# Windowed attention with relative position bias and a gated expert feed-forward

A Trainium2 kernel in raw Bass, and a series of changes to it. Each change is traced through the code, then its result is given.

The sync engine issues most of the loads, the tensor engine writes projections, scores and expert products into eight PSUM banks, and the scalar and vector engines drain those banks into SBUF while the pool engine builds constants and small statistics. Every bank has a `bank_filled` and a `bank_drained` semaphore, and `filled(...)`, `drained(...)` and `begin(...)` look up the count that belongs to each use of a bank. The main loops run over a step index `t`, with attention groups `j` of four window pairs and, from `LAG` on, expert steps `u`. Many buffers share SBUF bytes through cursors such as `tm_at` and `late`, so both reuse and data flow rest on explicit semaphore waits. Float32r products use a high half copied by one engine and a low half subtracted by another, as with `X2` and `XS`.

## The inputs

The reference program's inputs, by name, type and shape:

~~~text
x: float32 [2, 32, 32, 64]
L0_conv_W_prep: float32 [64, 1280]
L0_conv_b_prep: float32 [1280]
L0_conv_intrinsic: float32 [8, 15, 15, 65]
L0_conv_W_fin: float32 [256, 64]
L0_conv_b_fin: float32 [64]
L0_ffn_Wr: float32 [64, 8]
L0_ffn_br: float32 [8]
L0_ffn_ln_g: float32 [8, 64]
L0_ffn_ln_b: float32 [8, 64]
L0_ffn_W1: float32 [8, 64, 256]
L0_ffn_b1: float32 [8, 256]
L0_ffn_W2: float32 [8, 256, 64]
L0_ffn_b2: float32 [8, 64]
~~~

## The kernel

This version passes the check below. Parts that the changes do not touch are left out, as marked.

~~~python
from contextlib import ExitStack
import concourse.bass as bass
from concourse import mybir
F32 = mybir.dt.float32
F32R = mybir.dt.float32r
I32 = mybir.dt.int32
BF16 = mybir.dt.bfloat16
ALU = mybir.AluOpType
ACT = mybir.ActivationFunctionType
AX = mybir.AxisListType
P = 128
C = 64
NH, HD = 8, 32
WH = 8
WT = WH * WH
NW = 32
NPAIR = NW // 2
NG = NPAIR // 4
TOK = NW * WT
SIDE = 2 * WH - 1
NREL = SIDE * SIDE
NE, HID = 8, 256
EPS_C, EPS_T, EPS_S = 1e-6, 1e-5, 1e-5
QN, Q, K_, KM, V = range(5)
LAG = 16
KINDS = [QN, QN, KM, KM, Q, Q]
def make_plan():
    plan = [(("b1",), 3, 1)] + [(("xt", j), (0, 1, 2, 7)[j], 1) for j in range(NG)]
    def prep(c, n):
        return [(("bd", c, n), 4 + n, 1 if c else 2)]
# ... lines 31 to 89 left out
def metaformer_kernel(nc, x, W_prep, b_prep, rel, rel0, W_fin, b_fin, Wr, br, ln_g, ln_b, W1, b1,
# ... lines 91 to 104 left out
    with ExitStack() as ctx:
        sem = lambda name: ctx.enter_context(nc.semaphore(name))
        bank_filled = [sem(f"bank{b}_filled") for b in range(8)]
        bank_drained = [sem(f"bank{b}_drained") for b in range(8)]
        PS = [ctx.enter_context(nc.psum_tensor(f"PS{b}", [P, 512], F32)) for b in range(8)]
        def filled(*use):
            return bank_filled[at_fill[use][0]], at_fill[use][1]
        def drained(*use):
            return bank_drained[at_drain[use][0]], at_drain[use][1]
        base = 16640
        arena = ctx.enter_context(nc.sbuf_tensor("arena", [P, (229344 - base - 512) // 4], F32))
        cursor = [base]
        def sb(name, shape, dt=F32, at=None):
            size = 2 if dt == BF16 else 4
            for n in shape[1:]:
                size *= n
            size = -(-size // 32) * 32
            where = at if at is not None else cursor
            t = nc.alloc_sbuf_tensor_at(name, shape, dt, offset=where[0])
            where[0] += size
            return t
        XR = sb("XR", [P, NPAIR, C])
        W2s = sb("W2s", [P, 16, C])
        KT = sb("KT", [P, 2, TOK])
        XC = sb("XC", [P, TOK], F32R)
        WVH = sb("WVH", [P, 256], F32R)
        WVL = sb("WVL", [P, 256], F32R)
        WF = sb("WF", [P, 2, C])
        IDN = sb("IDN", [P, P])
        IDB = sb("IDB", [P, P], BF16)
        ONES2 = sb("ONES2", [P, 32])
        SEL = sb("SEL", [24, 4, P], BF16)
        TRI = sb("TRI", [P, NE, NE], BF16)
        BP = sb("BP", [P, 10])
# ... lines 139 to 141 left out
        LNG = sb("LNG", [P, NE])
        BRB = sb("BRB", [P, NE])
        WRs = sb("WRs", [P, NE])
        WRR = sb("WRR", [P, 2, NE], F32R)
        MV = sb("MV", [P, NPAIR, 2])
        RZ = sb("RZ", [P, 3, NG, 4])
        NHALF = sb("NHALF", [P, 32])
        BNS = sb("BNS", [P, 4, 6])
        tn_at = [cursor[0]]
        TN = sb("TN", [P, NPAIR, 4, 2, WT])
        tm_at = [cursor[0]]
        TM = sb("TM", [P, P, WT])
        bd_at = [[cursor[0]], [cursor[0] + 32768]]
        BD = [sb(f"BD{n}", [P, 2, 4, 1024]) for n in range(2)]
        region = cursor[0]
        XN = sb("XN", [P, NPAIR, 2, C], at=tm_at)
        CEN = sb("CEN", [P, P], at=tm_at)
        LNB = sb("LNB", [C, NE], at=tm_at)
        BFB = sb("BFB", [P, C], at=tm_at)
        RB = sb("RB", [NH, NREL], at=tm_at)
        EB = sb("EB", [NH, WH, SIDE, WH], at=tm_at)
        RS = sb("RS", [P, NPAIR], at=tm_at)
        VE = sb("VE", [P, NPAIR], at=tm_at)
        RA = sb("RA", [P, NPAIR], at=tm_at)
        NB = sb("NB", [P, NPAIR], at=tm_at)
        WS = sb("WS", [P, 1280], at=tm_at)
        REL = sb("REL", [P, 2, 2, NREL], at=tm_at)
        PN = sb("PN", [P, 2, WH, SIDE, WH], at=tm_at)
        W1E = sb("W1E", [C, NE * HID], at=tn_at)
        r_at = [region]
        WHI = sb("WHI", [P, 1024], F32R, at=r_at)
        WLO = sb("WLO", [P, 1024], F32R, at=r_at)
        XS = sb("XS", [P, NW, WT], F32R, at=r_at)
        ab_at = [r_at[0]]
        PM = sb("PM", [P, 2, WH, SIDE, WH], at=r_at)
        BI = sb("BI", [P, 4, WT], at=r_at)
        STG = [sb(f"STG{n}", [P, 2, 1024], at=r_at) for n in range(2)]
        late = [region]
        OR = sb("OR", [P, 8, 4, 2, HD + 1], at=late)
        ON = sb("ON", [P, 4, 2, 4, HD], at=late)
        ONT = sb("ONT", [P, 4, 2, P], at=late)
        VA = sb("VA", [P, 4, 4, 2], at=late)
        VB = sb("VB", [P, 4, 4, 2], at=late)
        RSC = sb("RSC", [P, 4, 4, 2], at=late)
        PX = sb("PX", [P, 4, NE], at=late)
        M1 = sb("M1", [P, 4], at=late)
        WARM = sb("WARM", [P, 1], at=tm_at)
        AR = sb("AR", [P, 4, NE], at=late)
        G3 = sb("G3", [P, 4, 3, NE], BF16, at=late)
        ab_at[0] = max(ab_at[0], late[0])
        SR = [sb(f"SR{n}", [P, 512], at=ab_at) for n in range(3)]
        SQ = [sb(f"SQ{n}", [P, 512], at=ab_at) for n in range(2)]
        BV = [sb(f"BV{n}", [P, NH, 2, HD + 1], at=ab_at) for n in range(3)]
        rest = [ab_at[0]]
        SSB = sb("SSB", [P, 512], at=rest)
        LG = sb("LG", [P, 4, NE], at=rest)
        PR = sb("PR", [P, 4, NE], at=rest)
        Z = sb("Z", [P, 4, C], at=rest)
        Z2 = sb("Z2", [P, 4, 2, C], at=rest)
        CG = sb("CG", [P, 4, NE, NE], at=rest)
        CE = sb("CE", [P, 4, NE, NE], BF16, at=rest)
# ... lines 203 to 207 left out
        GT = sb("GT", [24, TOK], BF16, at=bd_at[0])
        HR = [sb(f"HR{n}", [P, 512], at=bd_at[1]) for n in range(4)]
        GB = [sb(f"GB{n}", [P, 512], at=bd_at[1]) for n in range(2)]
        AC = [sb(f"AC{n}", [P, 512], at=bd_at[1]) for n in range(2)]
        GM = sb("GM", [P, 512], at=bd_at[1])
        scratch = nc.dram_tensor("bias_rows", [NH, WH, SIDE * WH], F32).ap()
        x_in = [sem(f"x_in{j}") for j in range(NG)]
        wprep_in = sem("wprep_in")
        w1e_in = sem("w1e_in")
        lnb_in = sem("lnb_in")
        b1_in = sem("b1_in")
        reln_in = sem("reln_in")
        relm_in = sem("relm_in")
        rel0_in = sem("rel0_in")
        small_in = sem("small_in")
        bias_out = sem("bias_out")
        bias_in = sem("bias_in")
        w1r_in = sem("w1r_in")
        result_out = sem("result_out")
# ... lines 227 to 265 left out
        def moved(c):
            return bd_in[c % 2], 4 * 16 * ((c + 1) // 2)
        block = ctx.enter_context(nc.Block())
        @block.sync
        def _(sp):
            for j in range(NG):
                sp.dma_start(XR[:, 4 * j:4 * j + 4, :], x[:, 4 * j:4 * j + 4, :]).then_inc(x_in[j], 16)
            sp.dma_start(W1E[:, :].rearrange("p (e h) -> p e h", e=NE), W1).then_inc(w1e_in, 16)
            sp.dma_start(REL[:, 0, :, :], rel[:, 0, :, :]).then_inc(reln_in, 16)
            sp.dma_start(WS[0:C, :], W_prep).then_inc(wprep_in, 16)
            sp.dma_start(WS[C:P, :], W_prep).then_inc(wprep_in, 16)
            sp.dma_start(B1[:, :], b1).then_inc(b1_in, 16)
            sp.dma_start(REL[:, 1, :, :], rel[:, 1, :, :]).then_inc(relm_in, 16)
            for dst, src in ((BP[:, :], b_prep),
                             (B2[:, :], b2), (LNG[0:C, :], ln_g), (LNG[C:P, :], ln_g),
                             (BFB[:, :], b_fin.partition_broadcast(P)),
                             (BRB[:, :], br.partition_broadcast(P)), (WRs[0:C, :], Wr), (WRs[C:P, :], Wr),
                             (WF[:, :, :], W_fin), (W2s[:, :, :], W2)):
                sp.dma_start(dst, src).then_inc(small_in, 16)
            for c in range(1, 6):
                for n in range(4):
                    sp.wait_ge(*drained("bd", c, n))
                if c == 1:
                    sp.wait_ge(bd_zeroed, 2)
                else:
                    sp.wait_ge(*filled("t", 8 * (c - 2) + 7))
                for h in range(4):
                    r = slice(HD * h, HD * h + HD)
                    sp.dma_start(BD[c % 2][r, :, h, :], STG[c % 2][r, :, :]).then_inc(bd_in[c % 2], 16)
                if c == 1:
                    sp.wait_ge(bias_rows, 1)
                    sp.dma_start(scratch, EB[:, :, :, :].rearrange("h j r c -> h j (r c)")).then_inc(bias_out, 16)
                    sp.wait_ge(bias_out, 16)
                    for g in range(2):
                        for oy in range(WH):
                            lo = (WH - 1 - oy) * WH
                            src = scratch[4 * g:4 * g + 4, :, lo:lo + WT].rearrange("h j i -> j h i")
                            r0 = g * C + oy * WH
                            sp.dma_start(BI[r0:r0 + WH, :, :], src).then_inc(bias_in, 16)
            sp.wait_ge(*filled("score", NPAIR // 2 - 1))
            for half in range(2):
                if half:
                    sp.wait_ge(w1l_ready, 4)
                for d in range(2):
                    sp.dma_start(W1R[d * C:d * C + C, :, :], W1[:, 4 * half:4 * half + 4, :]).then_inc(w1r_in, 16)
            for j in range(NG):
                sp.wait_ge(*drained("out", j))
                sp.dma_start(out[:, 4 * j:4 * j + 4, :], XR[:, 4 * j:4 * j + 4, :]).then_inc(result_out, 16)
            sp.wait_ge(result_out, 16 * NG)
        N_SMALL = 10
        NDVE = 3
        @block.gpsimd
        def _(pool):
            n = [0]
            def step(ins):
                n[0] += 1
                ins.then_inc(pool_step, 1)
                pool.wait_ge(pool_step, n[0])
            pool.dma_start(LNB[:, :], ln_b).then_inc(lnb_in, 16)
            pool.dma_start(RB[:, :], rel0).then_inc(rel0_in, 16)
            step(pool.memset(IDN[:, :], 0.0))
            pool.affine_select(out=IDN[:, :], in_=IDN[:, :], compare_op=ALU.not_equal, fill=1.0, base=0,
# ... lines 328 to 334 left out
            nc.gpsimd.tensor_tensor(WLO[:, :], WS[:, 0:V * 256], WHI[:, :].bitcast(F32),
                                    ALU.subtract).then_inc(wlo_ready, 1)
            pool.wait_ge(wlo_ready, 1)
            pool.memset(BD[1][:, :, :, :], 0.0).then_inc(bd_zeroed, 1)
            step(pool.memset(CEN[:, :], 0.0))
            step(pool.memset(CEN[0:C, 0:C], -1.0 / WT))
            step(pool.memset(CEN[C:P, C:P], -1.0 / WT))
            pool.wait_ge(consts_ready, 1)
            pool.tensor_tensor(CEN[:, :], CEN[:, :], IDN[:, :], ALU.add).then_inc(consts_ready, 1)
            pool.wait_ge(relm_in, 16)
            for ij in range(WH):
                src = REL[:, 1, :, :].rearrange("p g (r c) -> p g r c", c=SIDE)
                pool.tensor_copy(PM[:, :, ij, :, :], src[:, :, :, WH - 1 - ij:2 * WH - 1 - ij]).then_inc(pm_ready, 1)
            pool.wait_ge(small_in, 16 * N_SMALL)
            pool.wait_ge(xn_ready, NDVE)
            pool.wait_ge(xn2_ready, NG - NDVE)
# ... lines 351 to 362 left out
            step(pool.affine_select(out=TRI[:, :, :], in_=TRI[:, :, :], compare_op=ALU.is_gt, fill=0.0, base=0,
                                    pattern=[[1, NE], [-1, NE]], channel_multiplier=0))
            pool.tensor_copy(IDB[:, :], IDN[:, :]).then_inc(consts_ready, 1)
            pool.wait_ge(*filled("t", 31))
            pool.wait_ge(*moved(4))
# ... lines 368 to 374 left out
            G = nc.gpsimd
            for t in range(NPAIR + 12):
                j, r = divmod(t - 6, 4)
                if r == 0 and 0 <= j < NG:
                    pool.wait_ge(*drained("st", j))
                    vb = VB[:, :, :, :].rearrange("p q h g -> p (q h g)")
                    step(G.tensor_scalar(vb, vb, 0.0, 1.0 / (WT - 1), ALU.max, ALU.mult))
# ... lines 382 to 387 left out
                if r == 0 and 0 <= j < NG:
# ... lines 389 to 399 left out
                    pool.wait_ge(rz_ready, 3 * j + 2)
                    G.tensor_tensor(work, work, r2, ALU.mult).then_inc(rz_ready, 1)
                    pool.wait_ge(rz_ready, 3 * j + 3)
        @block.tensor
        def _(pe):
            def begin(*use):
                bank, count = before[use]
                if count:
                    pe.wait_ge(bank_drained[bank], count)
                return PS[bank]
            def end(ins, *use):
                ins.then_inc(bank_filled[at_fill[use][0]], 1)
            def shift_bias(experts):
                for e in experts:
                    for c in range(2):
                        m = nc.tensor.matmul(PS[3][:, 2 * e + c:2 * e + c + 1],
                                             W1E[:, e * HID + c * P:e * HID + c * P + P],
                                             LNB[:, e:e + 1], start=True, stop=True)
                return m
# ... lines 419 to 432 left out
            def centred(j):
                if j == 0:
                    pe.wait_ge(consts_ready, 2)
                ps = begin("xc", j)
                for n in range(4):
                    m = nc.tensor.matmul(ps[:, n * P:n * P + P],
                                         XN[:, 4 * j + n, :, :].rearrange("p d c -> p (d c)"), CEN[:, :],
                                         start=True, stop=True)
                end(m, "xc", j)
            def keys(g, s):
                ps = begin("k", g, s)
                end(project(ps, K_, g, XS[:, 8 * s:8 * s + 8, :]), "k", g, s)
            def project(ps, kind, g, moving):
                col = kind * 256 + g * P
                nc.tensor.matmul(ps[:, :], WHI[:, col:col + P], moving, start=True, stop=False)
                return nc.tensor.matmul(ps[:, :], WLO[:, col:col + P], moving, start=False, stop=True)
            pe.wait_ge(whi_ready, 1)
            pe.wait_ge(wlo_ready, 1)
            def prep(c, n):
                g, s = divmod(n, 2)
                half = c % 2
                if KINDS[c] == Q:
                    w0 = 16 * half + 8 * s
                    moving = XS[:, w0:w0 + 8, :]
                else:
                    moving = XS[:, 16 * s:16 * s + 16, 32 * half:32 * half + 32]
                ps = begin("bd", c, n)
                end(project(ps, KINDS[c], g, moving), "bd", c, n)
# ... lines 461 to 501 left out
            def values(t):
                ps = begin("v", t)
                nc.tensor.matmul(ps[:, 0:256], XC[:, t * P:t * P + P], WVH[:, :], start=True, stop=False)
                end(nc.tensor.matmul(ps[:, 0:256], XC[:, t * P:t * P + P], WVL[:, :], start=False, stop=True), "v", t)
# ... lines 506 to 526 left out
            def weighted(t):
                pe.wait_ge(*drained("score", t))
                pe.wait_ge(*drained("v", t))
                ps = begin("o", t)
                for h in range(4):
                    for g in range(2):
                        dst = ps[g * C:g * C + C, h * 66:h * 66 + 66]
                        m = nc.tensor.matmul(dst, SR[t % 3][:, (2 * h + g) * C:(2 * h + g) * C + C],
                                             BV[t % 3][:, 4 * g + h, :, :].rearrange("p w d -> p (w d)"),
                                             start=True, stop=True)
                end(m, "o", t)
            def squares(t):
                q = t % 4
                pe.wait_ge(sq_ready, t + 1)
                last = q == 3
                ps = begin("ss", t // 4) if last else begin("ss part", t)
                m = nc.tensor.matmul(ps[32 * q:32 * q + 32, :], ONES2[:, :], SQ[t % 2][:, :], start=True, stop=True)
                m.then_inc(bank_filled[4] if last else sq_used, 1)
            def hidden(n):
                u, r = divmod(n, 4)
                j, ep = divmod(u, 4)
                c, d = divmod(r, 2)
                col = (2 * ep + d) * HID + c * P
                ps = begin("h", n)
                nc.tensor.matmul(ps[:, :], W1H[:, col:col + P], X2[:, j * 512:j * 512 + 512], start=True, stop=False)
                end(nc.tensor.matmul(ps[:, :], W1L[:, col:col + P], X2[:, j * 512:j * 512 + 512],
                                     start=False, stop=True), "h", n)
            def down(u, c):
                ep = u % 4
                pe.wait_ge(*drained("h", 4 * u + 2 * c))
                pe.wait_ge(*drained("h", 4 * u + 2 * c + 1))
                ps = begin("e part", u) if c == 0 else PS[before[("e", u)][0]]
                for d in range(2):
                    m = nc.tensor.matmul(ps[d * C:d * C + C, :], W2s[:, 2 * (2 * ep + d) + c, :],
                                         HR[(2 * c + d) % 4][:, :], start=(c == 0), stop=(c == 1),
                                         skip_group_check=True)
                m.then_inc(down_done if c == 0 else bank_filled[before[("e", u)][0]], 1)
            for t in range(LAG + 4 * NG + 2):
                for use, _, _ in pe_steps(t):
                    kind, a = use[0], use[1]
                    if kind == "v":
                        if a == 0:
                            pe.wait_ge(wvh_ready, 1)
                            pe.wait_ge(wvl_ready, 1)
                            pe.wait_ge(*drained("xc", NG - 1))
                        values(a)
                    elif kind == "score":
# ... lines 574 to 584 left out
                    elif kind == "st":
                        pe.wait_ge(*drained("ss", a))
                        ps = begin("st", a)
                        for h in range(4):
# ... lines 589 to 600 left out
                    elif kind == "y":
                        if a == 0:
                            pe.wait_ge(small_in, 16 * N_SMALL)
                        pe.wait_ge(*drained("on", a, 1))
                        ps = begin("y", a)
                        for q in range(4):
# ... lines 607 to 610 left out
                    elif kind == "lg":
                        if a == 0:
                            pe.wait_ge(wrr_ready, 1)
                        pe.wait_ge(*drained("x2", a))
                        ps = begin("lg", a)
                        for q in range(4):
# ... lines 617 to 635 left out
                    elif kind == "gb":
                        if a % 4 == 0:
                            pe.wait_ge(*drained("gt", a // 4))
                        ps = begin("gb", a)
                        end(nc.tensor.matmul(ps[:, :], SEL[:, a % 4, :], GT[:, (a // 4) * 512:(a // 4) * 512 + 512],
                                             start=True, stop=True), "gb", a)
                    elif kind == "h":
                        if a == 0:
                            pe.wait_ge(w1h_ready, NE)
                            pe.wait_ge(w1l_ready, NE)
                        if a % 16 == 0:
                            pe.wait_ge(*drained("x2", a // 16))
                        hidden(a)
                    elif kind == "e part":
                        down(a, 0)
                    elif kind == "e":
                        down(a, 1)
                    elif kind == "out":
                        pe.wait_ge(gate_done, 3 * a + 3)
                        ps = begin("out", a)
                        for q in range(4):
                            m = nc.tensor.transpose(ps[:, q * P:q * P + P], AC[a % 2][:, q * P:q * P + P], IDN[:, :])
                        end(m, "out", a)
        def weight_steps(t):
            return {9: (0, 1), 10: (2, 3), 13: (4, 5), 14: (6, 7)}.get(t, ())
        def twice(x):
            return x.unsqueeze(1).to_broadcast([P, 2, C])
        def token_order(c, dst):
            return dst if KINDS[c] == Q else dst.rearrange("p (o w) -> p w o", w=NW)
        def spread_first(engine, add, heads):
            engine.wait_ge(bd_zeroed, 1)
            engine.wait_ge(half_zeroed, 1)
            for part in range(2):
                tokens = slice(16 * part, 16 * part + 16)
                for n in (0, 2, 1, 3):
                    g, s = divmod(n, 2)
                    if part == 0:
                        engine.wait_ge(*filled("bd", 0, n))
                    for h in heads:
                        r = slice(HD * h, HD * h + HD)
                        dst = token_order(0, BD[0][r, g, h, :])[:, 16 * s:16 * s + 16, tokens]
                        last = add(dst, PS[4 + n][r, :].rearrange("p (w o) -> p w o", w=16)[:, :, tokens],
                                   BP[r, 2 * KINDS[0] + g:2 * KINDS[0] + g + 1])
                    if part:
                        last.then_inc(bank_drained[4 + n], 1)
                    elif n == 3:
                        last.then_inc(half_spread, 1)
        def stage(engine, add, c, n):
            g, s = divmod(n, 2)
            if c >= 3:
                engine.wait_ge(*moved(c - 2))
            engine.wait_ge(*filled("bd", c, n))
            bias = BP[:, 2 * KINDS[c] + g:2 * KINDS[c] + g + 1]
            if KINDS[c] == Q:
                last = add(STG[c % 2][:, g, 512 * s:512 * s + 512], PS[4 + n][:, :], bias)
            else:
                last = add(token_order(c, STG[c % 2][:, g, :])[:, 16 * s:16 * s + 16, :],
                           PS[4 + n][:, :].rearrange("p (w o) -> p w o", w=16), bias)
            last.then_inc(bank_drained[4 + n], 1)
        def move_tn(engine, copy, tile, g):
            o0 = 4 * tile
            engine.wait_ge(*filled("t", tile))
            for w in range(2):
                src = PS[tile % 4][g * C:g * C + C, :].rearrange("p (o h t w) -> p w o h t", o=4, h=4, w=2)[:, w]
                last = copy(TN[w * C:w * C + C, :, :, g, o0:o0 + 4].rearrange("p t h o -> p o h t"), src)
            last.then_inc(bank_drained[tile % 4], 1)
        @block.scalar
        def _(act):
            A = nc.scalar.activation
            def act_spread(dst, src, bias):
                return A(dst, src, ACT.Identity, bias=bias)
            act.wait_ge(x_in[0], 16)
            A(WARM[:, :], XR[:, 0, 0:1], ACT.Gelu)
            act.wait_ge(reln_in, 16)
            for oj in range(WH):
                src = REL[:, 0, :, ::-1].rearrange("p g (y c) -> p g y c", c=SIDE)
                last = A(PN[:, :, oj, :, :], src[:, :, :, WH - 1 - oj:2 * WH - 1 - oj], ACT.Copy)
            last.then_inc(pn_ready, 1)
            act.wait_ge(wprep_in, 32)
            A(WHI[:, :], WS[:, 0:V * 256], ACT.Copy).then_inc(whi_ready, 1)
            act.wait_ge(rx_ready, 1)
            for j in range(NDVE, NG):
                for n in range(4 * j, 4 * j + 4):
                    last = A(XN[:, n, :, :], twice(XR[:, n, :]), ACT.Identity, scale=RS[:, n:n + 1], bias=NB[:, n:n + 1])
                last.then_inc(xn2_ready, 1)
            for j in range(NG):
                act.wait_ge(*filled("xt", j))
                A(XS[:, 8 * j:8 * j + 8, :].rearrange("p w o -> p (w o)"), PS[before[("xt", j)][0]][:, :],
                  ACT.Copy).then_inc(xhi_ready, 1)
            act.wait_ge(small_in, 16 * N_SMALL)
            spread_first(act, act_spread, range(2))
            A(WVH[:, :], WS[:, V * 256:], ACT.Copy).then_inc(wvh_ready, 1)
            A(WRR[:, 0, :], WRs[:, :], ACT.Copy).then_inc(wrh_ready, 1)
            for tile in range(32):
                c, i = divmod(tile, 8)
# ... lines 731 to 740 left out
                if c == 1:
                    j = i // 2
                    act.wait_ge(*filled("xc", j))
                    A(XC[:, 512 * j:512 * j + 512], PS[b][:, :], ACT.Copy).then_inc(xchi_ready, 1)
                elif c >= 2:
                    g, s = i % 4 // 2, 2 * (c - 2) + i // 4
# ... lines 747 to 749 left out
            def hidden_act(n):
                u, r = divmod(n, 4)
                ep = u % 4
                c, d = divmod(r, 2)
                col = 2 * (2 * ep + d) + c
                act.wait_ge(*filled("h", n))
                if n >= 4:
                    u0, c0 = divmod(n // 2 - 2, 2)
                    if c0:
                        act.wait_ge(*filled("e", u0))
                    else:
                        act.wait_ge(down_done, u0 + 1)
                b = n % 3
                A(HR[n % 4][:, :], PS[b][:, :], ACT.Gelu, bias=B1P[:, col:col + 1]).then_inc(bank_drained[b], 1)
            def high_half(t):
                j, r = divmod(t - 14, 4)
                if r == 0 and 0 <= j < NG:
                    act.wait_ge(*filled("x2", j))
                    A(X2[:, 512 * j:512 * j + 512], PS[6][:, :], ACT.Copy).then_inc(x2hi_ready, 1)
            def router_tanh(t):
                j, r = divmod(t - 16, 4)
                if r == 0 and 0 <= j < NG:
                    act.wait_ge(arg_ready, j + 1)
                    A(PX[:, :, :], AR[:, :, :], ACT.Tanh).then_inc(tanh_ready, 1)
            for t in range(LAG + 4 * NG + 1):
                if t < NPAIR:
                    for tv in ([0, 1] if t == 0 else [t + 1]):
# ... lines 777 to 783 left out
                        for w in range(2):
                            last = A(BV[tv % 3][w * C:w * C + C, :, w, 0:HD],
                                     PS[6][w * C:w * C + C, 0:256].rearrange("p (h d) -> p h d", h=NH), ACT.Copy)
                        last.then_inc(bank_drained[6], 1)
                        if t == 0 and tv == 0:
                            continue
                    act.wait_ge(*drained("score", t))
                    if t >= 2 and (t - 2) % 4 == 3:
                        act.wait_ge(*filled("ss", (t - 2) // 4))
# ... lines 793 to 795 left out
                if 1 <= t <= NPAIR:
# ... lines 797 to 802 left out
                    A(OR[:, a % 8, :, :, :].rearrange("p h w d -> p (h w d)"), PS[2 + a % 2][:, 0:264],
                      ACT.Copy).then_inc(bank_drained[2 + a % 2], 1)
                if 5 <= t and (t - 5) % 4 == 0 and (t - 5) // 4 < NG:
                    j = (t - 5) // 4
# ... lines 807 to 810 left out
                    act.wait_ge(*filled("ss", j))
                    A(SSB[:, :], PS[4][:, :], ACT.Copy).then_inc(bank_drained[4], 1)
                j, r = divmod(t - 10, 4)
                if r == 0 and 0 <= j < NG:
                    for half in range(2):
                        act.wait_ge(*filled("on", j, half))
                        if half == 0 and j >= 1:
                            act.wait_ge(*filled("y", j - 1))
                        for q in range(2):
                            src = PS[7 - 2 * half][:, 2 * q * P:2 * q * P + 2 * P].rearrange("p (w g o) -> p g w o", w=2, g=2)
                            last = A(ONT[:, 2 * half + q, :, :].rearrange("p g (w o) -> p g w o", w=2), src, ACT.Copy)
                        last.then_inc(bank_drained[7 - 2 * half], 1)
                for e in weight_steps(t):
                    if e % 4 == 0:
                        act.wait_ge(w1r_in, 32 * (e // 4 + 1))
                    A(W1H[:, e * HID:e * HID + HID], W1R[:, e % 4, :], ACT.Copy,
                      scale=LNG[:, e:e + 1]).then_inc(w1h_ready, 1)
                u = t - LAG
                if 0 <= u < 4 * NG:
                    if u == 0:
                        act.wait_ge(*filled("score", NPAIR - 1))
                        act.wait_ge(*drained("b1"))
                for n in range(4 * u, 4 * u + 4):
                    if n == 4 * u + 2:
                        high_half(t)
                        router_tanh(t)
                    if 0 <= u < 4 * NG:
                        hidden_act(n)
                if 1 <= u <= 4 * NG:
                    if u >= 3:
                        act.wait_ge(*drained("e", u - 3))
                    act.wait_ge(*filled("gb", u - 1))
                    A(GB[(u - 1) % 2][:, :], PS[5][:, :], ACT.Copy).then_inc(bank_drained[5], 1)
                j, r = divmod(t - 16, 4)
                if r == 0 and 0 <= j < NG:
                    act.wait_ge(*filled("gt", j))
                    A(GT[:, 512 * j:512 * j + 512], PS[6][0:24, 0:256].bitcast(BF16),
                      ACT.Copy).then_inc(bank_drained[6], 1)
        @block.vector
        def _(dve):
            n = [0]
            def step(ins):
                n[0] += 1
                ins.then_inc(dve_step, 1)
                dve.wait_ge(dve_step, n[0])
            V_ = nc.vector
            def inverse_root(y, v, work):
                step(V_.tensor_scalar(y.bitcast(I32), v.bitcast(I32), -0.5, float(0x5F3759DF), ALU.mult, ALU.add))
                for _ in range(3):
                    step(V_.scalar_tensor_tensor(out=work, in0=y, scalar=-0.5, in1=y, op0=ALU.mult, op1=ALU.mult))
                    step(V_.tensor_tensor(work, work, v, ALU.mult))
                    step(V_.scalar_tensor_tensor(out=y, in0=work, scalar=1.5, in1=y, op0=ALU.add, op1=ALU.mult))
            def moments(xin, j):
                for q in range(4):
                    last = V_.bn_stats(BNS[:, q, :], xin[:, q, :])
                step(last)
                for q in range(4):
                    last = V_.bn_aggr(MV[:, 4 * j + q, :], BNS[:, q, :])
                return last
            def normalise(dst, xin, root, j):
                for q in range(4):
                    last = V_.tensor_scalar(dst(q), xin(q), MV[:, 4 * j + q, 0:1], root(q), ALU.subtract, ALU.mult)
                return last
# ... lines 874 to 879 left out
            V_.scalar_tensor_tensor(out=NB[:, :], in0=MV[:, :, 0], scalar=-1.0, in1=RS[:, :], op0=ALU.mult,
                                    op1=ALU.mult).then_inc(rx_ready, 1)
            for j in range(NDVE):
                normalise(lambda q: XN[:, 4 * j + q, :, :], lambda q: twice(XR[:, 4 * j + q, :]),
                          lambda q: RS[:, 4 * j + q:4 * j + q + 1], j).then_inc(xn_ready, 1)
            for j in range(NG):
                dve.wait_ge(xhi_ready, j + 1)
                lo = XS[C:P, 8 * j:8 * j + 8, :].rearrange("p w o -> p (w o)")
                b = before[("xt", j)][0]
                V_.tensor_tensor(lo, PS[b][C:P, :], lo.bitcast(F32), ALU.subtract).then_inc(bank_drained[b], 1)
            def dve_spread(dst, src, bias):
                return V_.tensor_scalar(dst, src, bias, None, ALU.add)
            dve.wait_ge(small_in, 16 * N_SMALL)
            spread_first(dve, dve_spread, range(2, 4))
            dve.wait_ge(b1_in, 16)
            dve.wait_ge(*filled("b1"))
            V_.tensor_tensor(B1P[:, :], PS[3][:, 0:16], B1[:, :], ALU.add).then_inc(bank_drained[3], 1)
            dve.wait_ge(wvh_ready, 1)
            V_.tensor_tensor(WVL[:, :], WS[:, V * 256:], WVH[:, :].bitcast(F32), ALU.subtract).then_inc(wvl_ready, 1)
            dve.wait_ge(wrh_ready, 1)
            V_.tensor_tensor(WRR[:, 1, :], WRs[:, :], WRR[:, 0, :].bitcast(F32), ALU.subtract).then_inc(wrr_ready, 1)
            for c in range(4):
                for i in range(8):
                    tile = 8 * c + i
                    if c < 2:
                        move_tn(dve, V_.tensor_copy, tile, 1)
                        if tile in (1, 3):
                            stage(dve, dve_spread, 1, tile)
                        if tile == 4:
                            dve.wait_ge(rel0_in, 16)
                            for oj in range(WH):
                                src = RB[:, ::-1].rearrange("p (y c) -> p y c", c=SIDE)
                                last = V_.tensor_copy(EB[:, oj, :, :], src[:, :, WH - 1 - oj:2 * WH - 1 - oj])
                            last.then_inc(bias_rows, 1)
                        if c == 1 and i % 2:
                            j = i // 2
                            b = 4 + (j + 2) % 4
                            dve.wait_ge(xchi_ready, j + 1)
                            lo = XC[C:P, 512 * j:512 * j + 512]
                            V_.tensor_tensor(lo, PS[b][C:P, :], lo.bitcast(F32),
                                             ALU.subtract).then_inc(bank_drained[b], 1)
                    else:
                        i0 = 4 * (tile - 16)
                        if tile == 16:
# ... lines 924 to 926 left out
                            dve.wait_ge(wvl_ready, 1)
                        dve.wait_ge(*filled("t", tile))
                        bias = BI[:, :, i0:i0 + 4].rearrange("p h i -> p i h").unsqueeze(3)
                        V_.tensor_tensor(TM[:, :, i0:i0 + 4].rearrange("p (h w) i -> p i h w", h=4),
                                         PS[tile % 4][:, :].rearrange("p (i h w) -> p i h w", i=4, h=4),
                                         bias.to_broadcast([P, 4, 4, NW]), ALU.add)\
                            .then_inc(bank_drained[tile % 4], 1)
            dve.wait_ge(*drained("t", 15))
            for t in range(LAG + 4 * NG + 3):
                u = t - LAG - 2
                if 0 <= u < 4 * NG:
                    j, ep = divmod(u, 4)
                    if ep == 0 and j >= 2:
                        dve.wait_ge(*filled("out", j - 2))
                    dve.wait_ge(*drained("gb", u))
                    dve.wait_ge(*filled("e", u))
                    if u >= 2:
                        dve.wait_ge(gate_done, u - 1 - (u - 1) // 4)
                    b = 3 + u % 2
                    dst = AC[j % 2] if ep == 0 else GM
                    ins = V_.scalar_tensor_tensor(out=dst[:, :], in0=PS[b][:, :], scalar=B2[:, ep:ep + 1],
                                                  in1=GB[u % 2][:, :], op0=ALU.add, op1=ALU.mult)
                    ins.then_inc(bank_drained[b], 1)
                    if ep:
                        dve.wait_ge(*drained("e", u))
                        V_.tensor_tensor(AC[j % 2][:, :], AC[j % 2][:, :], GM[:, :], ALU.add).then_inc(gate_done, 1)
                j, r = divmod(t - LAG - 6, 4)
                if r == 0 and 0 <= j < NG:
                    y = XR[:, 4 * j:4 * j + 4, :]
                    dve.wait_ge(*filled("out", j))
# ... lines 957 to 964 left out
                        dve.wait_ge(*filled("o", t - 3))
                        dve.wait_ge(sq_ready, t - 2)
                    dve.wait_ge(*filled("score", t))
                    dst = SR[t % 3][:, :]
                    V_.tensor_tensor(dst, PS[t % 2][:, :], TN[:, t, :, :, :].rearrange("p h g o -> p (h g o)"),
                                     ALU.add).then_inc(bank_drained[t % 2], 1)
                for e in weight_steps(t - 1):
                    dve.wait_ge(w1h_ready, e + 1)
                    cols = slice(e * HID, e * HID + HID)
                    V_.scalar_tensor_tensor(out=W1L[:, cols], in0=W1R[:, e % 4, :], scalar=LNG[:, e:e + 1],
                                            in1=W1H[:, cols].bitcast(F32), op0=ALU.mult,
                                            op1=ALU.subtract).then_inc(w1l_ready, 1)
                j, r = divmod(t - 6, 4)
                if r == 0 and 0 <= j < NG:
                    q0 = (4 * j) % 8
                    dve.wait_ge(*drained("o", 4 * j + 3))
                    sums = OR[:, q0:q0 + 4, :, :, HD].rearrange("p q h w -> p q (h w)")
                    step(V_.scalar_tensor_tensor(out=VA[:, :, :, :].rearrange("p q h w -> p q (h w)"), in0=sums,
                                                 scalar=-1.0 / WT, in1=sums, op0=ALU.mult, op1=ALU.mult))
                    if j >= 1:
                        dve.wait_ge(rsc_ready, j)
                    dve.wait_ge(*filled("st", j))
                    ss = PS[5][:, :].rearrange("p (h q r) -> p q h r", h=4, q=4)[:, :, :, 0:2]
                    V_.tensor_tensor(VB[:, :, :, :], ss, VA[:, :, :, :], ALU.add).then_inc(bank_drained[5], 1)
                j, r = divmod(t - 9, 4)
                if r == 0 and 0 <= j < NG:
                    q0 = (4 * j) % 8
                    dve.wait_ge(rsc_ready, j + 1)
                    if j >= 1:
                        dve.wait_ge(*filled("on", j - 1, 0))
                        dve.wait_ge(*filled("on", j - 1, 1))
                    for q in range(4):
                        V_.tensor_tensor(ON[:, q, :, :, :].rearrange("p w h d -> p h w d"),
                                         OR[:, q0 + q, :, :, 0:HD],
                                         RSC[:, q, :, :].unsqueeze(3).to_broadcast([P, 4, 2, HD]),
                                         ALU.mult).then_inc(on_ready, 1)
                j, r = divmod(t - 12, 4)
                if r == 0 and 0 <= j < NG:
                    x1 = XR[:, 4 * j:4 * j + 4, :]
                    dve.wait_ge(*filled("y", j))
                    V_.tensor_tensor(x1, PS[7][:, 0:256].rearrange("p (q c) -> p q c", q=4), x1,
                                     ALU.add).then_inc(bank_drained[7], 1)
                    dve.wait_ge(*drained("y", j))
                    moments(x1, j).then_inc(mv_ready, 1)
                j, r = divmod(t - 13, 4)
                if r == 0 and 0 <= j < NG:
# ... lines 1011 to 1016 left out
                    V_.tensor_tensor(Z2[:, :, :, :], Z[:, :, :].unsqueeze(2).to_broadcast([P, 4, 2, C]),
                                     RZ[:, 1, j, :].unsqueeze(2).unsqueeze(3).to_broadcast([P, 4, 2, C]),
                                     ALU.mult).then_inc(z2_ready, 1)
                j, r = divmod(t - 14, 4)
                if r == 0 and 0 <= j < NG:
                    dve.wait_ge(x2hi_ready, j + 1)
                    lo = X2[C:P, 512 * j:512 * j + 512]
                    V_.tensor_tensor(lo, PS[6][C:P, :], lo.bitcast(F32), ALU.subtract).then_inc(bank_drained[6], 1)
                j, r = divmod(t - 15, 4)
                if r == 0 and 0 <= j < NG:
# ... lines 1027 to 1029 left out
                    V_.tensor_tensor(LG[:, :, :], LG[:, :, :], parts[:, :, 1, :], ALU.add)\
                        .then_inc(bank_drained[6], 1)
                    dve.wait_ge(*drained("lg", j))
                    dve.wait_ge(rz_ready, 3 * j + 3)
                    step(V_.tensor_tensor(LG[:, :, :], LG[:, :, :],
# ... lines 1035 to 1054 left out
                    V_.tensor_tensor(AR[:, :, :], LG[:, :, :], M1[:, :].unsqueeze(2).to_broadcast([P, 4, NE]),
                                     ALU.subtract).then_inc(arg_ready, 1)
                j, r = divmod(t - 16, 4)
                if r == 0 and 0 <= j < NG:
# ... lines 1059 to 1065 left out
                    step(V_.tensor_copy(G3[:, :, 1, :], PR[:, :, :]))
                    V_.tensor_tensor(G3[:, :, 2, :], PR[:, :, :], G3[:, :, 1, :], ALU.subtract).then_inc(g3_ready, 1)
def kernel(**inputs):
    import numpy as np
# ... lines 1070 to 1092 left out
    args = [nc.dram_tensor(f"in_{k}", v.shape, mybir.dt.from_np(v.dtype), kind="ExternalInput").ap()
            for k, v in arrays.items()]
    out = nc.dram_tensor("out", (P, NPAIR, C), F32, kind="ExternalOutput").ap()
# ... lines 1096 to 1100 left out
~~~

## The check

Each version is built for the chip and then run in the instruction-level simulator with its race detector on. The run must end, and the outputs must be finite and agree with the reference within bounds. A version can fail by a data race (a PSUM bank conflict among them), a semaphore race, a deadlock, NaN or inf, wrong values, a read of memory that it has not written, or a refusal by the build. The simulator fills memory that was never written with NaN and refuses most reads of bytes that still belong to an earlier tile.

## Change 1, to the kernel above

~~~diff
--- before.py
+++ after.py
@@ -891,6 +891,11 @@
                 return V_.tensor_scalar(dst, src, bias, None, ALU.add)
             dve.wait_ge(small_in, 16 * N_SMALL)
             spread_first(dve, dve_spread, range(2, 4))
+            dve.wait_ge(rel0_in, 16)
+            for oj in range(WH):
+                src = RB[:, ::-1].rearrange("p (y c) -> p y c", c=SIDE)
+                last = V_.tensor_copy(EB[:, oj, :, :], src[:, :, WH - 1 - oj:2 * WH - 1 - oj])
+            last.then_inc(bias_rows, 1)
             dve.wait_ge(b1_in, 16)
             dve.wait_ge(*filled("b1"))
             V_.tensor_tensor(B1P[:, :], PS[3][:, 0:16], B1[:, :], ALU.add).then_inc(bank_drained[3], 1)
@@ -905,12 +910,6 @@
                         move_tn(dve, V_.tensor_copy, tile, 1)
                         if tile in (1, 3):
                             stage(dve, dve_spread, 1, tile)
-                        if tile == 4:
-                            dve.wait_ge(rel0_in, 16)
-                            for oj in range(WH):
-                                src = RB[:, ::-1].rearrange("p (y c) -> p y c", c=SIDE)
-                                last = V_.tensor_copy(EB[:, oj, :, :], src[:, :, WH - 1 - oj:2 * WH - 1 - oj])
-                            last.then_inc(bias_rows, 1)
                         if c == 1 and i % 2:
                             j = i // 2
                             b = 4 + (j + 2) % 4
~~~

The vector engine's wait on `rel0_in` and its eight copies from `RB` into `EB` move from tile 4 of the `move_tn` loop to just after `spread_first`. Two things are to be checked: whether the bytes of `EB` have no other live user at the earlier point, and whether `rel0_in` reaches 16 without needing anything the vector engine does after that wait.

`EB` is placed by the cursor `tm_at`, which `XN`, `CEN`, `LNB`, `BFB` and `RB` have advanced by 8192 + 512 + 32 + 256 + 928 = 9920 bytes. `EB` takes the next 3840, and `RS`, `WS`, `REL` and `PN` follow, so none of them shares its bytes. `TM` starts at the same cursor and covers `EB`, but the vector engine first writes `TM` at tile 16, later in its own program than either position of the block. `spread_first` writes `BD[0]`, which begins past the 32768 bytes of `TM`. At the new point the bytes have no other live user.

The load is `pool.dma_start(RB[:, :], rel0).then_inc(rel0_in, 16)`, the second instruction of the pool block, with only the `LNB` load ahead of it and no wait. `rel0_in` therefore reaches 16 without the vector engine.

There is still one block and one increment of `bias_rows`, on the eighth copy. The kernel above rests on the same single increment, after the same eight copies in the vector engine's one in-order queue, so `sp.wait_ge(bias_rows, 1)` covers all eight as before.

Verdict: it passes the check.

Result: the version passed the check.

## Change 2, to the kernel above

~~~diff
--- before.py
+++ after.py
@@ -891,6 +891,11 @@
                 return V_.tensor_scalar(dst, src, bias, None, ALU.add)
             dve.wait_ge(small_in, 16 * N_SMALL)
             spread_first(dve, dve_spread, range(2, 4))
+            dve.wait_ge(rel0_in, 16)
+            for oj in range(WH):
+                src = RB[:, ::-1].rearrange("p (y c) -> p y c", c=SIDE)
+                last = V_.tensor_copy(EB[:, oj, :, :], src[:, :, WH - 1 - oj:2 * WH - 1 - oj])
+            last.then_inc(bias_rows, 1)
             dve.wait_ge(b1_in, 16)
             dve.wait_ge(*filled("b1"))
             V_.tensor_tensor(B1P[:, :], PS[3][:, 0:16], B1[:, :], ALU.add).then_inc(bank_drained[3], 1)
~~~

A copy of the block that fills `EB` from `RB` and increments `bias_rows` is placed after `spread_first` on the vector engine, and the block at tile 4 stays. Two things are to be checked: whether every write of `EB` is ordered against the DMA from `EB` to `scratch`, and whether `bias_rows` at 1 means that `EB` will not be written again.

For `c == 1` the sync engine waits for `drained("bd", 1, n)` over four `n`, for `bd_zeroed` at 2, and then for `bias_rows` at 1 before it issues the DMA from `EB` to `scratch`. On the vector engine the `bd` drains of that stage come from `stage(dve, dve_spread, 1, tile)` at tiles 1 and 3. The block that stayed runs under `if tile == 4:`, after the `move_tn` of tile 4, so none of these drains covers it.

`bias_rows` is now raised twice. The new block's eighth copy brings it to 1, and the old block's eighth copy brings it to 2. The sync engine asks only for 1, so that count says the first eight copies are done while eight more writes of `EB` are still to come.

The order of events is then open: once tile 3 is staged, the DMA may read `EB` while the copies at tile 4 write it. That is a data race between a DMA read and vector writes. Both blocks copy the same `RB`, so a chip would fetch the same numbers; the rule broken is the race detector's.

Verdict: it fails with a data race.

Result: the version failed with a data race.

~~~text
RaceCondition: Single-core race (core 0)
READ(EB_82) without proper synchronization with prior op WRITE(EB_82) which is DVE instruction #101, but this READ is only synchronized with DVE instructions through #98. The current op is SDMA packets on HWDGE queue of SP (qSPDynamicHW) engines 0,1,2,3,4,5,6,7 (#24 on engine 0).
Prior Instruction I-2676 : DVE TensorCopy wait:S[rel0_in]>=16 out=[dt.float32@EB_82_set:[[960, 8], [1, 120]]] in=[dt.float32@RB_81_set+217:[[225, 8], [-15, 15], [-1, 8]]] 
Current Instruction I-171 :  SP DMACopy wait:S[bias_rows_ready]>=1 out=[dt.float32@bias_rows_set:[[960, 8], [1, 960]]] in=[dt.float32@EB_82_set:[[960, 8], [1, 960]]] queue=qSPDynamicHW mode=Copy oob_is_err=True cce_op=AluOpType.bypass single_packet=False ant_dge_precooked=True  update:S[bias_out]+=16
~~~

## Change 3, to the kernel above

~~~diff
--- before.py
+++ after.py
@@ -651,10 +651,17 @@
                     elif kind == "e":
                         down(a, 1)
                     elif kind == "out":
-                        pe.wait_ge(gate_done, 3 * a + 3)
+                        last = a == NG - 1
+                        pe.wait_ge(gate_done, 3 * a + (2 if last else 3))
                         ps = begin("out", a)
-                        for q in range(4):
-                            m = nc.tensor.transpose(ps[:, q * P:q * P + P], AC[a % 2][:, q * P:q * P + P], IDN[:, :])
+                        for src in [AC[a % 2], GM] if last else [AC[a % 2]]:
+                            if src is GM:
+                                pe.wait_ge(*drained("e", 4 * NG - 1))
+                            for q in range(4):
+                                m = nc.tensor.matmul(ps[:, q * P:q * P + P], src[:, q * P:q * P + P], IDN[:, :],
+                                                     start=(q == 0 and src is not GM),
+                                                     stop=(q == 3 and (not last or src is GM)),
+                                                     is_transpose=True, skip_group_check=True)
                         end(m, "out", a)
         def weight_steps(t):
             return {9: (0, 1), 10: (2, 3), 13: (4, 5), 14: (6, 7)}.get(t, ())
@@ -820,6 +827,8 @@
                             src = PS[7 - 2 * half][:, 2 * q * P:2 * q * P + 2 * P].rearrange("p (w g o) -> p g w o", w=2, g=2)
                             last = A(ONT[:, 2 * half + q, :, :].rearrange("p g (w o) -> p g w o", w=2), src, ACT.Copy)
                         last.then_inc(bank_drained[7 - 2 * half], 1)
+                if t < LAG:
+                    high_half(t)
                 for e in weight_steps(t):
                     if e % 4 == 0:
                         act.wait_ge(w1r_in, 32 * (e // 4 + 1))
@@ -832,7 +841,8 @@
                         act.wait_ge(*drained("b1"))
                 for n in range(4 * u, 4 * u + 4):
                     if n == 4 * u + 2:
-                        high_half(t)
+                        if t >= LAG:
+                            high_half(t)
                         router_tanh(t)
                     if 0 <= u < 4 * NG:
                         hidden_act(n)
@@ -947,7 +957,7 @@
                     ins = V_.scalar_tensor_tensor(out=dst[:, :], in0=PS[b][:, :], scalar=B2[:, ep:ep + 1],
                                                   in1=GB[u % 2][:, :], op0=ALU.add, op1=ALU.mult)
                     ins.then_inc(bank_drained[b], 1)
-                    if ep:
+                    if ep and u < 4 * NG - 1:
                         dve.wait_ge(*drained("e", u))
                         V_.tensor_tensor(AC[j % 2][:, :], AC[j % 2][:, :], GM[:, :], ALU.add).then_inc(gate_done, 1)
                 j, r = divmod(t - LAG - 6, 4)
@@ -968,12 +978,6 @@
                     dst = SR[t % 3][:, :]
                     V_.tensor_tensor(dst, PS[t % 2][:, :], TN[:, t, :, :, :].rearrange("p h g o -> p (h g o)"),
                                      ALU.add).then_inc(bank_drained[t % 2], 1)
-                for e in weight_steps(t - 1):
-                    dve.wait_ge(w1h_ready, e + 1)
-                    cols = slice(e * HID, e * HID + HID)
-                    V_.scalar_tensor_tensor(out=W1L[:, cols], in0=W1R[:, e % 4, :], scalar=LNG[:, e:e + 1],
-                                            in1=W1H[:, cols].bitcast(F32), op0=ALU.mult,
-                                            op1=ALU.subtract).then_inc(w1l_ready, 1)
                 j, r = divmod(t - 6, 4)
                 if r == 0 and 0 <= j < NG:
                     q0 = (4 * j) % 8
@@ -986,6 +990,12 @@
                     dve.wait_ge(*filled("st", j))
                     ss = PS[5][:, :].rearrange("p (h q r) -> p q h r", h=4, q=4)[:, :, :, 0:2]
                     V_.tensor_tensor(VB[:, :, :, :], ss, VA[:, :, :, :], ALU.add).then_inc(bank_drained[5], 1)
+                for e in weight_steps(t - 1):
+                    dve.wait_ge(w1h_ready, e + 1)
+                    cols = slice(e * HID, e * HID + HID)
+                    V_.scalar_tensor_tensor(out=W1L[:, cols], in0=W1R[:, e % 4, :], scalar=LNG[:, e:e + 1],
+                                            in1=W1H[:, cols].bitcast(F32), op0=ALU.mult,
+                                            op1=ALU.subtract).then_inc(w1l_ready, 1)
                 j, r = divmod(t - 9, 4)
                 if r == 0 and 0 <= j < NG:
                     q0 = (4 * j) % 8
~~~

The last `out` step sums `AC` and `GM` through transposes in PSUM instead of a vector add, `high_half` runs earlier below `LAG`, and the `W1L` work follows the `VB` step. Two things are to be checked: whether the `GM` transposes add onto every `AC` quarter with `start` only at `q == 0`, and whether `gate_done` and `drained("e", 4 * NG - 1)` cover the final `AC` and `GM`.

In the last `out` step `a` is 3, and each pass writes four quarters of 128 columns, all 512 fp32 columns of one bank on 128 partitions. `start` is true only for `AC` at `q` = 0. The Trainium skill's PSUM page says this clears the written-bits of the whole bank, that later writes overwrite where a bit is clear and add where it is set, and that an fp32 transpose sets it. `AC` quarters 1 to 3 overwrite, and all four `GM` transposes add.

`gate_done` rises once per add at `ep` 1 to 3, and `u < 4 * NG - 1` leaves 11, matching 3 * 3 + 2. The eleventh is the add at `u` = 14 into `AC[1]`. `GM` is written at `u` = 15 by the op that drains the `e` bank, which `drained("e", 4 * NG - 1)` awaits.

The `LAG` guards copy group 0 once, at `t` = 14; the `W1H` copies it passes are wanted at the vector engine's `t` = 15, after its `Z2` write at `t` = 13, and by `hidden(0)`, which needs group 0 of `X2` itself. The printed waits on `w1l_ready` ask for 4 and `NE`, counts that `W1L` reaches at `t` = 11 and 15, behind the same `VB` steps before the change too, so the later `W1L` closes no circle.

Verdict: it passes the check.

Result: the version passed the check.
